# A change to a kernel

A Trainium2 kernel in Tile. Each change is traced through the code before it is run; then its result is given, and at the end why.

## The kernel

This version passes the check below. Parts that the changes do not touch are left out, as marked.

~~~python
from contextlib import ExitStack
import concourse.bass as bass
import concourse.tile as tile
from concourse import mybir
from concourse.masks import make_identity, make_upper_triangular
from concourse._compat import with_exitstack
F32 = mybir.dt.float32
F32R = mybir.dt.float32r
BF16 = mybir.dt.bfloat16
I32 = mybir.dt.int32
U32 = mybir.dt.uint32
U8 = mybir.dt.uint8
AF = mybir.ActivationFunctionType
ALU = mybir.AluOpType
AX = mybir.AxisListType
PSUM = bass.MemoryType.PSUM
# ... lines 17 to 20 left out
BINS = 16
# ... lines 22 to 55 left out
):
    nc = tc.nc
    B, N, F = out.shape
    E = h_en.shape[0]
    D = emb.shape[1]
    P = 128
    NT = N // P
    NP = B // 2
    C = 512
    NCH = N // C
    JT = C // P
    BF = B * F
    assert 2 * F == P and 2 * E == P and fc_w.shape[1] == P and B == 8 and N % C == 0 and BF == C
    const = ctx.enter_context(tc.tile_pool(name="const", bufs=1))
    dram = ctx.enter_context(tc.tile_pool(name="dram", bufs=1, space=DRAM))
    adj_pool = ctx.enter_context(tc.tile_pool(name="adj", bufs=1, side="right"))
    def cols(c, n=C):
        return slice(c * n, (c + 1) * n)
    turn = [0]
    def evacuate(dst, src):
        turn[0] ^= 1
        if turn[0]:
            nc.scalar.copy(dst, src)
        else:
            nc.vector.tensor_copy(dst, src)
    def on_diagonal(pool, w, name):
        t = pool.tile([P, P], F32, name=name)
        nc.vector.memset(t, 0.0)
        for b in range(2):
            nc.sync.dma_start(t[b * F:(b + 1) * F, b * F:(b + 1) * F], w)
        return t
# ... lines 87 to 91 left out
        return t
    def to_rows(psum, tag, bufs, tiles):
        t = psum.tile([P, C], F32, tag=tag, name=tag, bufs=bufs)
# ... lines 95 to 111 stand in the diff
        nc.gpsimd.tensor_tensor(rstd, vare, neg_half[:, :groups], ALU.pow)
        nc.vector.tensor_tensor(dst, xc, rstd[:, :, None].to_broadcast([P, groups, F]), ALU.mult)
    def grouped(a):
        return a.rearrange("p t (b f) -> p (t b) f", f=F)
    def split(pool, src, tag, bufs, shape, eng=nc.vector, pin=False):
        hi = pool.tile(shape, F32R, tag=f"{tag}h", name=f"{tag}h", bufs=bufs)
        lo = pool.tile(shape, F32R, tag=f"{tag}l", name=f"{tag}l", bufs=bufs)
        kept = tc.keep_in_program_order if pin else lambda i: i
        kept(nc.scalar.copy(hi, src))
        kept(eng.tensor_tensor(lo, src, hi.bitcast(F32) if eng is nc.gpsimd else hi, ALU.subtract))
        return hi, lo
    def mm(*args, **kw):
        tc.keep_in_program_order(nc.tensor.matmul(*args, **kw))
    def transpose(dst, src):
        tc.keep_in_program_order(nc.tensor.transpose(dst, src, ident))
    ident = const.tile([P, P], F32, name="ident")
    make_identity(nc, ident)
    ident_r = const.tile([P, P], F32R, name="ident_r")
    nc.vector.tensor_copy(ident_r, ident)
    ones = const.tile([P, P], F32, name="ones")
    nc.vector.memset(ones, 1.0)
    neg_half = const.tile([P, 32], F32, name="neg_half")
# ... lines 134 to 140 stand in the diff
    wrong = const.tile([P, 6], F32, name="wrong")
    nc.vector.memset(wrong, 0.0)
    va_scope = ExitStack()
    va = va_scope.enter_context(tc.tile_pool(name="va", bufs=1))
    hy_scope = ExitStack()
    hy = hy_scope.enter_context(tc.tile_pool(name="hy", bufs=1))
# ... lines 147 to 149 left out
    def staged(name):
        return va.tile([P, JT, P], F32, tag="x", name=name, bufs=2)
    def load_adj(t):
        tc.keep_in_program_order(nc.gpsimd.dma_start(adj[t], adj_t[t * P:(t + 1) * P, :]))
# ... lines 154 to 160 left out
    hs_hbm = dram.tile([N, HROW], F32, name="hs_hbm")
    x1_hbm = [dram.tile([P, NT, P], F32, name=f"x1_hbm{p}") for p in range(NP)]
    x2_hbm = [dram.tile([P, NT, P], F32, name=f"x2_hbm{p}") for p in range(NP - 1)]
    inv_hbm = dram.tile([P, N], F32, name="inv_hbm")
    gs_hbm = dram.tile([N, BF], F32, name="gs_hbm")
    u0_hbm = [dram.tile([P, N], F32, name=f"u0_hbm{p}") for p in range(NP)]
    u3_hbm = [dram.tile([P, N], F32, name=f"u3_hbm{p}") for p in range(NP)]
    XT, XB = 1, NP
    adj = [adj_pool.tile([P, N], F32R, name=f"adj{t}") for t in range(NT - XT)]
    hrows = {}
    def fetch_rows(t):
        if t < NT and t not in hrows:
            hrows[t] = hy.tile([P, HROW], F32, tag="hrow", name="hrow", bufs=3)
            tc.keep_in_program_order(nc.gpsimd.indirect_dma_start(
                out=hrows[t], out_offset=None, in_=hs_hbm[:],
                in_offset=bass.IndirectOffsetOnAxis(ap=order[:, t:t + 1], axis=0),
            ))
    one_hot = {}
    def slots(t, psum, tag, bufs):
        pt = psum.tile([E, P], F32, tag=tag, name="pslot", bufs=bufs)
        transpose(pt, hrows[t][:, BF + 8:])
        slot = hy.tile([P, P], BF16, tag="slot", name="slot", bufs=2)
        for i in range(2):
            nc.scalar.copy(slot[i * E:(i + 1) * E, :], pt)
        one_hot[t] = []
        for s in range(sum(n > t for n in SLOT_TILES)):
            o = hrp.tile([P, P], F32R, tag="o", name="o", bufs=17)
            if t == 0:
                tc.keep_in_program_order(
                    nc.vector.tensor_scalar(o, slot, float(s + 1), None, op0=ALU.is_equal)
                )
            else:
                far = hy.tile([P, P], BF16, tag="far", name="far", bufs=2)
                nc.scalar.activation(far, slot, AF.Abs, bias=number[:, s:s + 1])
                nc.scalar.activation(o, far, AF.Relu, bias=1.0, scale=-1.0)
            one_hot[t].append(o)
    def load_x(dst, p, c):
# ... lines 198 to 203 stand in the diff
    def parts(p, c):
        part[c] = split(va, xc.pop((p, c)), f"v{c}", 1, [P, JT, P], nc.gpsimd, p == 0)
    def products():
        deg1 = hy.tile([P, NT], F32, name="deg1")
        def degrees(g):
            du = pph.tile([P, 2, C], F32, tag="ph", name=f"du{g}", bufs=2)
            for t in range(NT):
                for i in range(2):
                    mm(
                        du[:, i, :], lhsT=ones_r, rhs=adj[t][:, cols(2 * g + i)], start=t == 0, stop=t == NT - 1
                    )
                    yield
            for i in range(2):
                c = 2 * g + i
                r = slice(c * P // NCH, (c + 1) * P // NCH)
                evacuate(deg4[r, :], du[r, i, :])
        def inverses():
# ... lines 221 to 226 left out
            nc.gpsimd.tensor_tensor(dinv, deg1, neg_half[:, :NT], ALU.pow)
            nc.vector.tensor_scalar(d1, pdc, 1.0, None, op0=ALU.max)
            nc.vector.reciprocal(deg1, deg1)
            for _ in range(8):
                yield
            for c in range(NCH):
# ... lines 233 to 236 left out
                row = va.tile([P, C], F32, tag="ut", name="inv", bufs=2)
                nc.scalar.copy(row, pt)
                nc.sync.dma_start(inv_hbm[:, cols(c)], row)
                for _ in range(4):
                    yield
        for p in range(NP):
            for g in range(2):
                own = (2 * g, 2 * g + 1)
                ug = pph.tile([P, 2, C], F32, tag="ph", name="ug", bufs=2)
                u = {c: ug[:, c % 2, :] for c in own}
                turning = inverses() if p == 0 and g == 1 else iter(())
                for t in range(NT):
                    for i in range(2):
                        for c in own:
                            mm(
                                u[c], lhsT=part[t // JT][i][:, t % JT, :], rhs=adj[t][:, cols(c)],
                                start=t == 0 and i == 0, stop=t == NT - 1 and i == 1,
                            )
# ... lines 255 to 260 stand in the diff
                            parts(p + 1, c)
                        if g == 1 and c < 2 or g == 0 and c >= 2:
                            fetch(p + 1, (c + 2) % NCH)
                for c in own:
                    ut = va.tile([P, C], F32, tag="ut", name="ut", bufs=2)
                    nc.scalar.copy(ut, u[c])
                    nc.sync.dma_start(u0_hbm[p][:, cols(c)], ut)
                if p == 0 and g == 0:
                    yield from degrees(0)
# ... lines 270 to 276 stand in the diff
        pa_scope = ExitStack()
        pa = pa_scope.enter_context(tc.tile_pool(name="pa", bufs=1))
        xs_scope = ExitStack()
        xs = xs_scope.enter_context(tc.tile_pool(name="xs", bufs=1, side="right"))
# ... lines 281 to 287 left out
        def fetch_xt(t):
            if t < NT:
                xt[t] = xs.tile([P, NP, P], F32, tag="xt", name="xt", bufs=XB)
# ... lines 291 to 293 left out
        so_scope = ExitStack()
        so = so_scope.enter_context(tc.tile_pool(name="so", bufs=1))
# ... lines 296 to 304 left out
        for s in range(BINS):
            nc.gpsimd.memset(caps[:, s:s + 1], float(P * SLOT_TILES[s]) if s < len(SLOT_TILES) else 0.0)
        tri_e = so.tile([E, E], BF16, name="tri_e")
# ... lines 308 to 320 stand in the diff
        nc.vector.memset(bd66, 0.0)
        w0t = so.tile([F, P], F32, name="w0t")
        a2 = so.tile([F, 2], F32, name="a2")
        for b in range(2):
            nc.scalar.dma_start(w0t[:, cols(b, F)], w0_t)
        for i, v in enumerate((a_node, a_gn)):
# ... lines 327 to 335 left out
        pw = pps.tile([P, 2], F32, tag="sm", name="pw", bufs=2)
        nc.tensor.matmul(pw, lhsT=w0t, rhs=a2, start=True, stop=True)
        for b in range(2):
            s = slice(b * F, (b + 1) * F)
# ... lines 340 to 342 left out
        nc.vector.tensor_reduce(deg, m_n, AX.X, ALU.add)
# ... lines 344 to 348 left out
        gt = so.tile(bins, F32, name="gt")
        nc.vector.tensor_tensor(gt, deg[:, :, None].to_broadcast(bins), i16, ALU.is_gt)
        gts = so.tile([P, BINS], F32, name="gts")
        nc.vector.tensor_reduce(gts, gt.rearrange("p t b -> p b t"), AX.X, ALU.add)
# ... lines 353 to 376 left out
        pcm = pph.tile([P, 2, C], F32, tag="ph", name="pcm", bufs=2)
# ... lines 378 to 391 left out
        wide = [P, NT, NT]
        nc.vector.tensor_tensor(
            ge, rank[:, :, None].to_broadcast(wide), over[:, None, 0:NT].to_broadcast(wide), ALU.is_gt
        )
        nc.vector.tensor_reduce(tl, ge, AX.X, ALU.add)
# ... lines 397 to 399 left out
        nc.vector.tensor_tensor(
            ge, tl[:, :, None].to_broadcast(wide), iota[:, None, 0:NT].to_broadcast(wide), ALU.is_equal
        )
        val = so.tile([P, NT, 2, NT], BF16, name="val")
        nc.vector.tensor_tensor(
            val[:, :, 0, :], ge, iota[:, 0:NT, None].to_broadcast(wide), ALU.mult
        )
        nc.vector.tensor_scalar(val[:, :, 1, :], ge, row, None, op0=ALU.mult)
        po = pps.tile([P, 2, NT], F32, tag="sm", name="po", bufs=2)
# ... lines 409 to 412 left out
                po.rearrange("p i t -> p (i t)"), lhsT=ohq,
                rhs=val[:, t].rearrange("p i t -> p (i t)"), start=t == 0, stop=t == NT - 1,
            )
# ... lines 416 to 424 stand in the diff
        G = B // 2
        for t in range(NT):
            ph = pph.tile([P, 2, C], F32, tag="ph", name="ph", bufs=2)
            for p in range(NP):
                nc.tensor.matmul(
                    ph[:, p // 2, (p % 2) * 2 * (F + 2):(p % 2 + 1) * 2 * (F + 2)], lhsT=xt[t][:, p, :],
# ... lines 431 to 433 left out
            hv = ph[:, :, 0:G * (F + 2)].rearrange("p k (g c) -> p k g c", c=F + 2)
# ... lines 435 to 440 left out
            nc.scalar.copy(st[:, BF + 8:], slot[:, t, :])
# ... lines 442 to 474 left out
        adj_end = ctx.enter_context(tc.tile_pool(name="adj_end", bufs=1, side="right"))
        adj += [adj_end.tile([P, N], F32R, name=f"adj{t}") for t in range(NT - XT, NT)]
        load_adj(len(paced) + 3)
        fetch_rows(0)
        fetch_rows(1)
# ... lines 480 to 484 left out
        pa_scope.close()
        hrp_scope = ExitStack()
        hrp = hrp_scope.enter_context(tc.tile_pool(name="hrp", bufs=1))
        ta_scope = ExitStack()
        ta = ta_scope.enter_context(tc.tile_pool(name="ta", bufs=1, side="right"))
        places["small"] = lambda shape, name: pps.tile(shape, F32, tag="sm", name=name, bufs=2)
        filler = products()
        fill(10)
# ... lines 493 to 502 left out
        pht = pps.tile([P, 2, P], F32, tag="sm", name="pht", bufs=2)
        for q in range(2):
            transpose(pht[:, q, :], he[:, 2 * q:2 * q + 2, :].rearrange("p b f -> p (b f)"))
        fill(8)
        het = ta.tile([P, 2, P], F32, name="het")
# ... lines 508 to 515 stand in the diff
        tsm = ta.tile([P, 2, G], F32, name="tsm")
        sc = ta.tile([P, 2, G], F32, name="sc")
        nc.vector.tensor_tensor(tab, agg, age[:, None, :].to_broadcast([P, G, F]), ALU.mult)
        nc.vector.tensor_reduce(sc[:, 0, :], tab, AX.X, ALU.add)
# ... lines 520 to 524 left out
        lower, upper = slice(0, E), slice(E, P)
        def stack(dst, src, name, pin):
            kept = tc.keep_in_program_order if pin else lambda i: i
            rounded = ta.tile(list(src.shape), F32R, name=name)
            kept(nc.scalar.copy(dst[lower, 0], src[lower]))
            kept(nc.scalar.copy(rounded[upper], src[upper]))
            kept(nc.scalar.copy(dst[lower, 1], src[upper]))
            kept(nc.vector.tensor_tensor(dst[upper, 0], src[lower], dst[lower, 0], ALU.subtract))
            kept(nc.vector.tensor_tensor(dst[upper, 1], src[upper], rounded[upper], ALU.subtract))
        stack(tab2.rearrange("p (k n) -> p k n", k=2), tab.rearrange("p g f -> p (g f)"), "tabr", False)
        pse = pps.tile([P, 2, 2], F32, tag="sm", name="pse", bufs=2)
        for q in range(2):
            for b in range(2):
                mm(pse[:, q, b:b + 1], lhsT=tf[:, b, q, :], rhs=av_col, start=True, stop=True)
# ... lines 539 to 542 left out
        nc.vector.tensor_reduce(
            wrong[:, 3:4], sc.rearrange("p i b -> p (i b)"), AX.X, ALU.max, apply_absolute_value=True
        )
        nc.vector.tensor_scalar(wrong[:, 2:4], wrong[:, 2:4], LIMIT, None, op0=ALU.is_gt)
        stack(ts2.rearrange("p (i k g) -> p k i g", i=2, k=2), tsm, "tsr", True)
# ... lines 548 to 553 stand in the diff
            both = split(pool, chunk(k), "v", 2, [P, JT, P])
            for j in range(JT):
                t = k * JT + j
                for i, half in enumerate(both):
                    for c in range(NCH):
                        own = plus_identity and k == c
                        ends = t == NT - 1 and i == 1
                        nc.tensor.matmul(
                            u[c], lhsT=half[:, j, :], rhs=adj[t][:, cols(c)],
                            start=t == 0 and i == 0, stop=ends and not own,
                        )
                        if own:
                            nc.tensor.matmul(
                                u[c][:, cols(j, P)], lhsT=half[:, j, :], rhs=ident_r,
# ... lines 568 to 570 left out
    with ExitStack() as pb_scope:
        pps = pb_scope.enter_context(tc.tile_pool(name="pb_ps", bufs=1, space=PSUM))
# ... lines 573 to 579 stand in the diff
            S = len(ohs)
            ps = pps.tile([P, 12, 2, B], F32, tag="ps", name="ps", bufs=1)
            for s, o in enumerate(ohs):
                mm(ps[:, s].rearrange("p i b -> p (i b)"), lhsT=o, rhs=ts2, start=True, stop=True)
            R = pl.tile([P, 13, B], F32, tag="R", name="R", bufs=2)
            nc.vector.tensor_tensor(
                R[:, 0:S], ps[:, 0:S, 0, :], hrow[:, None, BF:BF + 8].to_broadcast([P, S, B]), ALU.add
            )
            nc.vector.tensor_reduce(R[:, S], ps[:, 0:S, 1, :].rearrange("p s b -> p b s"), AX.X, ALU.add)
            nc.vector.reciprocal(R[:, 0:S + 1], R[:, 0:S + 1])
            co = pl.tile([P, 12, B], F32, tag="co", name="co", bufs=2)
            nc.vector.tensor_tensor(
# ... lines 592 to 612 stand in the diff
                nc.scalar.activation(y, z, AF.Exp, bias=-1.0)
                nc.vector.scalar_tensor_tensor(y, z, 1.0, y, op0=ALU.max, op1=ALU.min)
# ... lines 615 to 624 left out
    hrp_scope.close()
    hy_scope.close()
    pending = []
    def later(n, f):
        pending.append([n, f])
    def tick():
        for e in pending:
# ... lines 632 to 773 stand in the diff
    for p in range(2):
        nc.scalar.dma_start(xn[p], x2_hbm[p][:])
    fill(40)
    nc.scalar.dma_start(xn[2], x2_hbm[2][:])
    for _ in filler:
# ... lines 779 to 785 stand in the diff
        emb_n = cp.tile([P, NT, D], F32, name="emb_n")
        nc.scalar.dma_start(emb_n, emb.rearrange("(t p) d -> p t d", p=P))
        bias = cp.tile([P, NT, F], F32, name="bias")
        with tc.tile_pool(name="apt", bufs=1) as ap_:
            el = ap_.tile([P, N], F32R, name="el")
            er = ap_.tile([P, N], F32R, name="er")
            with tc.tile_pool(name="apt0", bufs=1) as a0:
                et = a0.tile([P, N], F32, name="et")
# ... lines 794 to 798 left out
                nc.scalar.copy(el, et)
                nc.scalar.copy(er, et)
                for part, e, rows in ((0, el, (32, 64)), (1, el, (96, 128)), (2, er, (64, 128))):
                    s = slice(*rows)
                    nc.vector.tensor_tensor(e[s, :], et[s, :], e[s, :], ALU.subtract)
# ... lines 804 to 806 left out
                nc.vector.tensor_reduce(nrm, sq, AX.X, ALU.add)
                nc.vector.tensor_reduce(wrong[:, 5:6], nrm, AX.X, ALU.max)
                nc.vector.tensor_scalar(wrong[:, 5:6], wrong[:, 5:6], SUM_LIMIT, None, op0=ALU.is_gt)
                with tc.tile_pool(name="bias_ps", bufs=1, space=PSUM) as xps:
                    nb = C // F
                    for k in range(NT // nb):
# ... lines 813 to 817 left out
                        nc.scalar.copy(bias[:, k * nb:(k + 1) * nb, :], pb)
            with tc.tile_pool(name="apt1", bufs=1) as a1, tc.tile_pool(
# ... lines 820 to 827 left out
                        pt = a1.tile([P, C], F32, tag="pt", name="pt", bufs=4)
# ... lines 829 to 846 left out
        with tc.tile_pool(name="l2", bufs=1) as lp, tc.tile_pool(name="l2_ps", bufs=1, space=PSUM) as lps:
# ... lines 848 to 854 left out
            for p in range(NP):
                u1n = lp.tile([P, NT, P], F32, tag="u1n", name=f"u1n{p}")
                u = product(lp, lps, lambda k, p=p: xn[p][:, k * JT:(k + 1) * JT, :])
                for c in range(NCH):
                    ut = lp.tile([P, C], F32, tag="ut", name="ut", bufs=1)
# ... lines 860 to 863 left out
                for c in range(NCH):
                    tiles = range(c * JT, (c + 1) * JT)
# ... lines 866 to 899 left out
    with tc.tile_pool(name="l3", bufs=1) as lp, tc.tile_pool(name="l3_ps", bufs=1, space=PSUM) as lps:
# ... lines 901 to 916 left out
        for dst, l, r in ((bd_v2, bd_2, bd_v), (bd_e2, bd_2, bd_e), (be[:, 0, :], b2c.to_broadcast([P, P]), bd_e)):
            pm = lps.tile([P, P], F32, tag="mm", name="pm", bufs=2)
            nc.tensor.matmul(pm, lhsT=l, rhs=r, start=True, stop=True)
            nc.vector.tensor_copy(dst, pm)
        pm = lps.tile([P, 1], F32, tag="mm", name="pm1", bufs=2)
# ... lines 922 to 924 left out
        def factor(c, h, w, bias):
            pr = lps.tile([P, JT, P], F32, tag="mm", name="pr", bufs=2)
            for j in range(JT):
                mm(pr[:, j, :], lhsT=h[:, cols(j, P)], rhs=w, start=True, stop=True)
            src = pr
            if bias is not None:
                src = lp.tile([P, JT, P], F32, tag="src", name="src", bufs=1)
# ... lines 932 to 946 left out
            po = lps.tile([P, JT, P], F32, tag="mm", name="po", bufs=2)
# ... lines 948 to 975 left out
                    pl = lps.tile([1, 1], F32, tag="mm", name="pl", bufs=2)
# ... lines 977 to 982 left out
        for p in range(NP):
            h_next = [None] * NCH
            for step in range(STEPS):
                last = step == STEPS - 1
                w_v, bias = (bd_v, b1) if step == 0 else (bd_v2, b1s)
                for g in range(2):
                    own = (2 * g, 2 * g + 1)
# ... lines 990 to 1053 left out
):
    nc = tc.nc
    B, N, F = x.shape
    E = h_en.shape[0]
    D = emb.shape[1]
    P = 128
    NT = N // P
    NP = B // 2
    C = 512
    NCH = N // C
    JT = C // P
    assert 2 * F == P and 2 * E == P and fc_w.shape[1] == P and B % 2 == 0 and N % C == 0
    const = ctx.enter_context(tc.tile_pool(name="const", bufs=1))
    dram = ctx.enter_context(tc.tile_pool(name="dram", bufs=1, space=DRAM))
    def cols(c, n=C):
        return slice(c * n, (c + 1) * n)
    xn = const.tile([P, NP, NT, P], F32, name="xn")
# ... lines 1071 to 1091 left out
    def on_diagonal(pool, w, name):
        t = pool.tile([P, P], F32, name=name)
        nc.vector.memset(t, 0.0)
        for b in range(2):
            nc.sync.dma_start(t[b * F:(b + 1) * F, b * F:(b + 1) * F], w)
        return t
# ... lines 1098 to 1115 left out
    def layernorm(pool, r, dst, groups=2 * JT):
        mean = pool.tile([P, groups], F32, tag="ln_m", name="ln_m", bufs=2)
        nc.vector.tensor_reduce(mean, r, AX.X, ALU.add)
        xc = pool.tile([P, groups, F], F32, tag="ln_c", name="ln_c", bufs=1)
        nc.vector.scalar_tensor_tensor(
            xc, mean[:, :, None].to_broadcast([P, groups, F]), -1.0 / F, r,
            op0=ALU.mult, op1=ALU.add,
        )
        sq = pool.tile([P, groups, F], F32, tag="ln_s", name="ln_s", bufs=1)
        nc.scalar.activation(sq, xc, AF.Square)
        var = pool.tile([P, groups], F32, tag="ln_v", name="ln_v", bufs=2)
        nc.vector.tensor_reduce(var, sq, AX.X, ALU.add)
        vare = pool.tile([P, groups], F32, tag="ln_e", name="ln_e", bufs=2)
        nc.vector.tensor_scalar(vare, var, 1.0 / F, EPS, op0=ALU.mult, op1=ALU.add)
        rstd = pool.tile([P, groups], F32, tag="ln_r", name="ln_r", bufs=2)
        nc.gpsimd.tensor_tensor(rstd, vare, neg_half[:, :groups], ALU.pow)
        nc.vector.tensor_tensor(dst, xc, rstd[:, :, None].to_broadcast([P, groups, F]), ALU.mult)
    def grouped(a):
        return a.rearrange("p t (b f) -> p (t b) f", f=F)
    with ExitStack() as l0:
        c0 = l0.enter_context(tc.tile_pool(name="c0", bufs=1))
        bd_w = on_diagonal(c0, w0, "bd_w")
        bd_ind = on_diagonal(c0, w_ind, "bd_ind")
        fcb_col = column(c0, fc_b, "fcb_col", 1)
        av_col = column(c0, av, "av_col", 1)
        fcz = c0.tile([P, 2, P], F32, name="fcz")
        nc.vector.memset(fcz, 0.0)
        avz = c0.tile([P, 2, 2, P], F32, name="avz")
# ... lines 1144 to 1149 left out
        with ExitStack() as hy:
            keep = hy.enter_context(tc.tile_pool(name="keep", bufs=1))
            h_t, gn_b, c_t, half_ge, neg_ha, one_a = ([] for _ in range(6))
            with tc.tile_pool(name="pre", bufs=1) as pre, tc.tile_pool(
                name="pre_ps", bufs=2, space=PSUM
            ) as pps:
# ... lines 1156 to 1169 left out
                for p in range(NP):
# ... lines 1171 to 1180 left out
                    for c in range(NCH):
                        tiles = range(c * JT, (c + 1) * JT)
                        pt = to_rows(pps, "tr", 2, [xn[:, p, t, :] for t in tiles])
                        evacuate(x_t[:, cols(c)], pt)
                        ph = pps.tile([P, C], F32, tag="mm", name="ph", bufs=4)
                        nc.tensor.matmul(ph, lhsT=bd_w, rhs=x_t[:, cols(c)], start=True, stop=True)
                        evacuate(ht[:, cols(c)], ph)
                        pn = pps.tile([P, C], F32, tag="mm", name="pn", bufs=4)
# ... lines 1189 to 1194 left out
                        pg = pps.tile([P, C], F32, tag="mm", name="pg", bufs=4)
                        nc.tensor.matmul(pg, lhsT=bd_gn, rhs=ht[:, cols(c)], start=True, stop=True)
                        evacuate(gb[:, cols(c)], pg)
                        psc = pps.tile([P, C], F32, tag="mm", name="psc", bufs=4)
# ... lines 1199 to 1210 left out
                    for c in range(NCH):
                        tiles = range(c * JT, (c + 1) * JT)
# ... lines 1213 to 1243 left out
                    pf = pps.tile([P, 2, E], F32, tag="sm", name="pf")
# ... lines 1245 to 1264 left out
                    wide = [P, NT * 2, E]
# ... lines 1266 to 1271 left out
                    for c in range(NCH):
                        tiles = range(c * JT, (c + 1) * JT)
# ... lines 1274 to 1278 left out
            with tc.tile_pool(name="edge", bufs=1) as ep, tc.tile_pool(
# ... lines 1280 to 1321 left out
        adj_pool = ctx.enter_context(tc.tile_pool(name="adj", bufs=1, side="right"))
        adj = []
# ... lines 1324 to 1328 left out
        def product(psum, lhs, plus_identity=False):
            u = [psum.tile([P, C], F32, tag=f"u{c}", name=f"u{c}", bufs=1) for c in range(NCH)]
            for t in range(NT):
                for c in range(NCH):
                    own = plus_identity and t // JT == c
# ... lines 1334 to 1343 left out
        dinv = const.tile([P, NT], F32, name="dinv")
        with tc.tile_pool(name="deg_b", bufs=1) as dbp:
            inv_deg = dbp.tile([P, N], F32, name="inv_deg")
            with tc.tile_pool(name="deg", bufs=1) as dp, tc.tile_pool(
                name="deg_ps", bufs=2, space=PSUM
            ) as dps:
                part = dp.tile([P, N], F32, name="part")
# ... lines 1351 to 1353 left out
                for c in range(NCH):
                    pd = dps.tile([P, C], F32, tag="pd", name="pd")
# ... lines 1356 to 1367 left out
            with tc.tile_pool(name="mix", bufs=1) as mp, tc.tile_pool(
                name="mix_ps", bufs=1, space=PSUM
            ) as mps:
                for p in range(NP):
                    u = product(mps, lambda t, p=p: xn[:, p, t, :])
                    for c in range(NCH):
                        gt = mp.tile([P, C], F32, tag="gt", name="gt", bufs=2)
                        nc.sync.dma_start(gt, g_hbm[p][:, cols(c)])
                        ut = mp.tile([P, C], F32, tag="ut", name="ut", bufs=2)
                        nc.scalar.copy(ut, u[c])
                        pi = mps.tile([P, C], F32, tag="mm", name="pi", bufs=4)
                        nc.tensor.matmul(pi, lhsT=bd_ind, rhs=ut, start=True, stop=True)
                        ind = mp.tile([P, C], F32, tag="ind", name="ind", bufs=2)
                        nc.vector.tensor_tensor(ind, pi, inv_deg[:, cols(c)], ALU.mult)
                        tt = []
                        for b in range(2):
                            for k, src in enumerate((ind, gt)):
                                pf = mps.tile([P, C], F32, tag="mm", name="pf", bufs=4)
                                nc.tensor.matmul(pf, lhsT=fcz[:, b, :], rhs=src, start=True, stop=True)
                                t1 = mp.tile([P, C], F32, tag="t1", name="t1", bufs=4)
                                nc.scalar.activation(t1, pf, AF.Tanh, bias=fcb_col)
                                tt.append((b, k, t1))
                        pd = mps.tile([P, C], F32, tag="mm", name="pd", bufs=4)
                        for i, (b, k, t1) in enumerate(tt):
                            nc.tensor.matmul(pd, lhsT=avz[:, b, k, :], rhs=t1, start=i == 0, stop=i == 3)
                        th = mp.tile([P, C], F32, tag="th", name="th", bufs=1)
# ... lines 1394 to 1402 left out
    with tc.tile_pool(name="l1", bufs=1) as lp, tc.tile_pool(name="l1_ps", bufs=1, space=PSUM) as lps:
        bd_w1 = on_diagonal(lp, w1_t, "bd_w1")
        for p in range(NP):
# ... lines 1406 to 1410 left out
            for c in range(NCH):
                ut = lp.tile([P, C], F32, tag="ut", name="ut", bufs=3)
                evacuate(ut, u[c])
                po = lps.tile([P, JT, P], F32, tag="mm", name="po", bufs=4)
# ... lines 1415 to 1424 left out
    with tc.tile_pool(name="l2c", bufs=1) as cp:
# ... lines 1426 to 1428 left out
        with tc.tile_pool(name="apt", bufs=1) as ap_:
# ... lines 1430 to 1434 left out
            with tc.tile_pool(name="max_ps", bufs=1, space=PSUM) as xps:
                rmax = ap_.tile([P, NT], F32, name="rmax")
                for t in range(NT):
                    part = ap_.tile([P, 2], F32, tag="part", name="part", bufs=2)
# ... lines 1439 to 1462 left out
            with tc.tile_pool(name="apt_ps", bufs=1, space=PSUM) as aps:
# ... lines 1464 to 1469 left out
                        pt = ap_.tile([P, C], F32, tag="pt", name="pt", bufs=4)
# ... lines 1471 to 1490 left out
        with tc.tile_pool(name="l2", bufs=1) as lp, tc.tile_pool(name="l2_ps", bufs=1, space=PSUM) as lps:
# ... lines 1492 to 1502 left out
                    ut = lp.tile([P, C], F32, tag="ut", name="ut", bufs=1)
# ... lines 1504 to 1543 left out
    with tc.tile_pool(name="l3", bufs=1) as lp, tc.tile_pool(name="l3_ps", bufs=1, space=PSUM) as lps:
# ... lines 1545 to 1569 left out
                        ut = lp.tile([P, C], F32, tag="ut", name="ut", bufs=2)
# ... lines 1571 to 1574 left out
                        ph = lps.tile([P, C], F32, tag="mm", name="ph", bufs=4)
# ... lines 1576 to 1579 left out
                        po = lps.tile([P, JT, P], F32, tag="mm", name="po", bufs=4)
# ... lines 1581 to 1622 left out
    B, N, F = a["x"].shape
    xt = a["x"].reshape(B // 2, 2, N // 128, 128, F).transpose(2, 1, 4, 0, 3).reshape(N // 128, 2 * F, B // 2, 128)
    xn = a["x"].reshape(B // 2, 2, N // 512, 4, 128, F).transpose(0, 2, 4, 3, 1, 5)
    xn = xn.reshape(B // 2, N // 512, 128, 4, 2 * F)
# ... lines 1627 to 1668 left out
~~~

## The check

Each version is built for the chip and then run in the instruction-level simulator with its race detector on. The run must end, and the outputs must be finite and agree with the reference within bounds. A version can fail by a data race, a semaphore race, a deadlock, NaN or inf, wrong values, a read of memory that it has not written, or a refusal by the build. The simulator fills memory that was never written with NaN and refuses most reads of bytes that still belong to an earlier tile. Tile gives a tile its slot at its first write; tiles of one tag take their slots in the order in which the code first writes them, while other ready work may be reordered; a deadlock over slots is found when the kernel is built.

## Change 1, to the kernel above

~~~diff
--- before.py
+++ after.py
@@ -95,17 +95,21 @@
         for j, a in enumerate(tiles):
             nc.tensor.transpose(t[:, cols(j, P)], a, ident)
         return t
-    def layernorm(pool, r, dst, groups=2 * JT):
-        mean = pool.tile([P, groups], F32, tag="ln_m", name="ln_m", bufs=2)
-        nc.vector.tensor_reduce(mean, r, AX.X, ALU.add)
+    def layernorm(pool, r, dst, groups=2 * JT, centred=False):
         xc = pool.tile([P, groups, F], F32, tag="ln_c", name="ln_c", bufs=1)
-        nc.vector.scalar_tensor_tensor(
-            xc, mean[:, :, None].to_broadcast([P, groups, F]), -1.0 / F, r,
-            op0=ALU.mult, op1=ALU.add,
-        )
-        nc.scalar.activation(r, xc, AF.Square)
+        if centred:
+            squares, xc = xc, r
+        else:
+            mean = pool.tile([P, groups], F32, tag="ln_m", name="ln_m", bufs=2)
+            nc.vector.tensor_reduce(mean, r, AX.X, ALU.add)
+            nc.vector.scalar_tensor_tensor(
+                xc, mean[:, :, None].to_broadcast([P, groups, F]), -1.0 / F, r,
+                op0=ALU.mult, op1=ALU.add,
+            )
+            squares = r
+        nc.scalar.activation(squares, xc, AF.Square)
         var = pool.tile([P, groups], F32, tag="ln_v", name="ln_v", bufs=2)
-        nc.vector.tensor_reduce(var, r, AX.X, ALU.add)
+        nc.vector.tensor_reduce(var, squares, AX.X, ALU.add)
         vare = pool.tile([P, groups], F32, tag="ln_e", name="ln_e", bufs=2)
         nc.vector.tensor_scalar(vare, var, 1.0 / F, EPS, op0=ALU.mult, op1=ALU.add)
         rstd = pool.tile([P, groups], F32, tag="ln_r", name="ln_r", bufs=2)
@@ -134,7 +138,7 @@
     nc.vector.memset(neg_half, -0.5)
     dinv = const.tile([P, NT], F32, name="dinv")
     fcav = const.tile([P, 2, 2, P], F32, name="fcav")
-    fcz, avz = fcav[:, 0], fcav[:, 1]
+    fc2, av2 = fcav[:, 0, 0], fcav[:, 0, 1, 0:F]
     bd_ind = const.tile([P, P], F32, name="bd_ind")
     fcb_col = const.tile([P, 1], F32, name="fcb_col")
     av_col = const.tile([P, 1], F32, name="av_col")
@@ -198,6 +202,7 @@
         nc.sync.dma_start(dst, x_n[p, c])
     places = {}
     xc, part = {}, {}
+    mixed, free = set(), set()
     def fetch(p, c):
         xc[p, c] = staged("xc")
         load_x(xc[p, c], p, c)
@@ -255,6 +260,8 @@
                             if t > 1:
                                 next(turning, None)
                             yield
+                    if p == NP - 1 and g == 1 and t % JT == JT - 1:
+                        first_parts(t // JT, free)
                     if p + 1 < NP and t % JT == JT - 1:
                         c = t // JT
                         if g == 1:
@@ -270,7 +277,12 @@
                     yield from degrees(1)
     def fill(n):
         for _ in range(n):
-            next(filler, None)
+            if next(filler, None) == "wait":
+                break
+    def first_parts(c, where):
+        where.add(c)
+        if c in mixed and c in free:
+            l1_parts(0, c)
     ph_scope = ExitStack()
     pph = ph_scope.enter_context(tc.tile_pool(name="ph", bufs=1, space=PSUM))
     with tc.tile_pool(name="pa_ps", bufs=1, space=PSUM) as pps:
@@ -308,13 +320,11 @@
         make_upper_triangular(nc, tri_e, 1.0, diag=True)
         for dst, v in ((fcb_col, fc_b), (av_col, av)):
             nc.gpsimd.dma_start(dst, v.rearrange("(n o) -> n o", o=1))
-        for t in (fcz, bd_ind):
-            nc.gpsimd.memset(t, 0.0)
+        nc.gpsimd.memset(bd_ind, 0.0)
         for b in range(2):
             s = slice(b * F, (b + 1) * F)
-            nc.gpsimd.dma_start(fcz[s, b, :], fc_w)
+            nc.gpsimd.dma_start(fc2[s, :], fc_w)
             nc.gpsimd.dma_start(bd_ind[s, s], w_ind)
-        nc.gpsimd.memset(avz, 0.0)
         age = hy.tile([P, F], F32, name="age")
         nc.gpsimd.dma_start(age, bass.AP(tensor=a_ge.tensor, offset=a_ge.offset, ap=[[0, P], [1, F]]))
         bd66 = pa.tile([P, 2, F + 2], F32, name="bd66")
@@ -416,9 +426,7 @@
         olo = so.tile([P, NT], F32, name="olo")
         nc.vector.tensor_copy(olo, po[:, 1, :])
         nc.vector.scalar_tensor_tensor(order, po[:, 0, :], float(P), olo, op0=ALU.mult, op1=ALU.add)
-        for b in range(2):
-            s = slice(b * F, (b + 1) * F)
-            nc.vector.tensor_copy(avz[:, b, s], av_col.to_broadcast([P, F]))
+        nc.vector.tensor_copy(av2, av_col.to_broadcast([P, F]))
         so_scope.close()
         seen = pa.tile([P, NT, B, 2], F32, name="seen")
         pagg = pps.tile([P, C], F32, tag="agg", name="pagg", bufs=1)
@@ -508,8 +516,9 @@
         nc.scalar.copy(het, pht)
         tf = ta.tile([P, 2, 2, P], F32, name="tf")
         for b in range(2):
+            s = slice(b * F, (b + 1) * F)
             pf = pps.tile([P, 2, P], F32, tag="sm", name="pf", bufs=2)
-            mm(pf, lhsT=fcz[:, b, :], rhs=het, start=True, stop=True)
+            mm(pf, lhsT=fc2[s, :], rhs=het[s], start=True, stop=True)
             nc.scalar.activation(tf[:, b], pf, AF.Tanh, bias=fcb_col)
         fill(8)
         tab = ta.tile([P, G, F], F32, name="tab")
@@ -548,6 +557,8 @@
         slots(0, pps, "sm", 2)
         fill(6)
         ta_scope.close()
+    mix_scope = ExitStack()
+    mp0 = mix_scope.enter_context(tc.tile_pool(name="mix0", bufs=1, side="right"))
     def product(pool, psum, chunk, plus_identity=False):
         u = [psum.tile([P, C], F32, tag=f"u{c}", name=f"u{c}", bufs=1) for c in range(NCH)]
         for k in range(NCH):
@@ -573,7 +584,9 @@
         places["small"] = lambda shape, name: pps.tile(shape, F32, tag="mm", name=name, bufs=3)
         pl = pb_scope.enter_context(tc.tile_pool(name="pl", bufs=1))
         def begin(t):
-            fetch_rows(t + 2)
+            k = tiles.index(t)
+            for ahead in tiles[k + 2:k + 3]:
+                fetch_rows(ahead)
             hrow = hrows.pop(t)
             both = split(hrp, hrow[:, 0:BF], "hr", 2, [P, BF], nc.vector if t == 0 else nc.gpsimd, t == 0)
             ohs = one_hot.pop(t)
@@ -592,21 +605,22 @@
                 co[:, 0:S], ps[:, 0:S, 1, :], R[:, S:S + 1, :].to_broadcast([P, S, B]), ALU.mult
             )
             return S, both, ohs, R, co
+        tiles = [*range(NT - 2), NT - 1, NT - 2]
         now = begin(0)
-        slots(1, pps, "mm", 3)
-        for t in range(NT):
+        slots(tiles[1], pps, "mm", 3)
+        for k, t in enumerate(tiles):
             S, both, ohs, R, co = now
             acc = pl.tile([P, B, F], F32, tag="acc", name="acc", bufs=2)
             for s in range(S):
                 pz = pps.tile([P, C], F32, tag="mm", name="pz", bufs=3)
                 for i, (l, r) in enumerate(((ident_r, both[0]), (ident_r, both[1]), (ohs[s], tab2))):
                     mm(pz, lhsT=l, rhs=r, start=i == 0, stop=i == 2)
-                if s == 0 and t + 1 < NT:
+                if s == 0 and k + 1 < NT:
                     fill(3)
-                    now = begin(t + 1)
-                fill(7)
-                if s == max(0, S - 5) and t + 2 < NT:
-                    slots(t + 2, pps, "mm", 3)
+                    now = begin(tiles[k + 1])
+                fill(5)
+                if s == max(0, S - 5) and k + 2 < NT:
+                    slots(tiles[k + 2], pps, "mm", 3)
                 z = pz.rearrange("p (b f) -> p b f", f=F)
                 nc.vector.tensor_tensor(z, z, R[:, s, :, None].to_broadcast([P, B, F]), ALU.mult)
                 y = pl.tile([P, B, F], F32, tag="y", name="y", bufs=3)
@@ -632,142 +646,159 @@
             e[0] -= 1
         while pending and pending[0][0] <= 0:
             pending.pop(0)[1]()
-    mix_scope = ExitStack()
+    lp_scope = ExitStack()
+    lp = lp_scope.enter_context(tc.tile_pool(name="l1", bufs=1))
     mp = mix_scope.enter_context(tc.tile_pool(name="mix", bufs=1, side="right"))
-    inv_row = mp.tile([P, N], F32, name="inv_row")
-    nc.scalar.dma_start(inv_row, inv_hbm[:])
     lps_scope = ExitStack()
     lps = lps_scope.enter_context(tc.tile_pool(name="l1_ps", bufs=1, space=PSUM))
+    bd_w1 = on_diagonal(lp, w1_t, "bd_w1")
+    w1_m = lp.tile([P, 1], F32, name="w1_m")
+    nc.vector.tensor_reduce(w1_m, bd_w1, AX.X, ALU.add)
+    nc.vector.tensor_scalar(w1_m, w1_m, 1.0 / F, None, op0=ALU.mult)
+    for b in range(2):
+        s = slice(b * F, (b + 1) * F)
+        nc.vector.tensor_scalar(bd_w1[s, s], bd_w1[s, s], w1_m[s], None, op0=ALU.subtract)
     def wide(c):
         return slice(c * JT, (c + 1) * JT)
-    gts, inds, tts = {}, {}, {}
-    def mix_parts(i):
+    uts, invs, gts, inds, tts, rs = {}, {}, {}, {}, {}, {}
+    steps = NP * NCH
+    def mix_load(i):
+        if i < steps:
+            p, c = divmod(i, NCH)
+            uts[i] = mp0.tile([P, C], F32, tag="ut0", name="ut0", bufs=2)
+            nc.sync.dma_start(uts[i], u0_hbm[p][:, cols(c)])
+            invs[i] = mp0.tile([P, C], F32, tag="inv0", name="inv0", bufs=2)
+            nc.sync.dma_start(invs[i], inv_hbm[:, cols(c)])
+    def mix_ind(i):
+        pi = lps.tile([P, C], F32, tag="mm", name="pi", bufs=4)
+        mm(pi, lhsT=bd_ind, rhs=uts.pop(i), start=True, stop=True)
+        inds[i] = mp.tile([P, C], F32, tag="ind", name="ind", bufs=3)
+        nc.vector.tensor_tensor(inds[i], pi, invs.pop(i), ALU.mult)
+    def mix_g(i):
         p, c = divmod(i, NCH)
         gn = mp.tile([P, JT, P], F32, tag="gn", name="gn", bufs=2)
         nc.sync.dma_start(
             gn, gs_hbm[c * C:(c + 1) * C, p * P:(p + 1) * P].rearrange("(t p) f -> p t f", p=P)
         )
-        ut = mp.tile([P, C], F32, tag="ut0", name="ut0", bufs=2)
-        nc.sync.dma_start(ut, u0_hbm[p][:, cols(c)])
-        pi = lps.tile([P, C], F32, tag="mm", name="pi", bufs=4)
-        mm(pi, lhsT=bd_ind, rhs=ut, start=True, stop=True)
-        inds[i] = mp.tile([P, C], F32, tag="ind", name="ind", bufs=2)
-        nc.vector.tensor_tensor(inds[i], pi, inv_row[:, cols(c)], ALU.mult)
+        rs[i] = mp.tile([P, JT, P], F32, tag="r", name="r", bufs=2)
+        load_x(rs[i], p, c)
         pg = lps.tile([P, C], F32, tag="mm", name="pg", bufs=4)
         for j in range(JT):
             transpose(pg[:, cols(j, P)], gn[:, j, :])
         gts[i] = mp.tile([P, C], F32, tag="gt", name="gt", bufs=2)
         nc.scalar.activation(gts[i], pg, AF.Identity, bias=-1.0)
+        nc.gpsimd.tensor_tensor(rs[i], rs[i], gn, ALU.add)
     def mix_scores(i):
-        tts[i] = []
-        for b in range(2):
-            t1 = []
-            for src in (inds[i], gts[i]):
+        t1 = []
+        for src in (inds[i], gts[i]):
+            for b in range(2):
+                s = slice(b * F, (b + 1) * F)
                 pf = lps.tile([P, C], F32, tag="mm", name="pf", bufs=4)
-                mm(pf, lhsT=fcz[:, b, :], rhs=src, start=True, stop=True)
+                mm(pf, lhsT=fc2[s, :], rhs=src[s, :], start=True, stop=True)
                 t1.append(mp.tile([P, C], F32, tag="t1", name="t1", bufs=4))
                 nc.scalar.activation(t1[-1], pf, AF.Tanh, bias=fcb_col)
-            nc.gpsimd.tensor_tensor(t1[0], t1[0], t1[1], ALU.subtract)
-            tts[i].append(t1[0])
+        for b in range(2):
+            nc.gpsimd.tensor_tensor(t1[b], t1[b], t1[2 + b], ALU.subtract)
+        tts[i] = t1[0:2]
+        nc.gpsimd.tensor_tensor(inds[i], inds[i], gts[i], ALU.subtract)
     def mix_weigh(i):
         pd = lps.tile([P, C], F32, tag="mm", name="pd", bufs=4)
         for b in range(2):
-            mm(pd, lhsT=avz[:, b, :], rhs=tts[i][b], start=b == 0, stop=b == 1)
+            mm(pd[b * F:(b + 1) * F, :], lhsT=av2, rhs=tts[i][b], start=True, stop=True)
         th = mp.tile([P, C], F32, tag="th", name="th", bufs=1)
         nc.scalar.activation(th, pd, AF.Tanh, scale=0.5)
-        ind, gt = inds[i], gts[i]
-        nc.vector.tensor_tensor(ind, ind, gt, ALU.subtract)
-        nc.vector.scalar_tensor_tensor(ind, th, 1.0, ind, op0=ALU.add, op1=ALU.mult)
-        nc.vector.scalar_tensor_tensor(ind, ind, 0.5, gt, op0=ALU.mult, op1=ALU.add)
+        nc.vector.scalar_tensor_tensor(inds[i], th, 1.0, inds[i], op0=ALU.add, op1=ALU.mult)
     def mix_end(i):
         p, c = divmod(i, NCH)
-        r = mp.tile([P, JT, P], F32, tag="r", name="r", bufs=2)
-        load_x(r, p, c)
+        r = rs.pop(i)
         pt = lps.tile([P, C], F32, tag="mm", name="pt", bufs=4)
         for j in range(JT):
             transpose(pt[:, cols(j, P)], inds[i][:, cols(j, P)])
-        nc.vector.tensor_tensor(r, pt.rearrange("p (t f) -> p t f", f=P), r, ALU.add)
+        nc.vector.scalar_tensor_tensor(
+            r, pt.rearrange("p (t f) -> p t f", f=P), 0.5, r, op0=ALU.mult, op1=ALU.add
+        )
         layernorm(mp, grouped(r), grouped(r))
         nc.sync.dma_start(x1_hbm[p][:, wide(c), :], r)
+        if p == 0:
+            first_parts(c, mixed)
     def l1_parts(p, c):
-        y = lp.tile([P, JT, P], F32, tag="y", name="y", bufs=2)
+        y = staged("y")
         nc.sync.dma_start(y, x1_hbm[p][:, wide(c), :])
-        nc.vector.tensor_tensor(y, y, dinv[:, wide(c), None].to_broadcast([P, JT, P]), ALU.mult)
-        part[c] = split(lp, y, f"v{c}", 1, [P, JT, P])
+        nc.gpsimd.tensor_tensor(y, y, dinv[:, wide(c), None].to_broadcast([P, JT, P]), ALU.mult)
+        part[p, c] = split(va, y, f"v{c}", 1, [P, JT, P])
     def l1_end(p, c, ut):
         po = lps.tile([P, JT, P], F32, tag="mm", name="po", bufs=4)
         for j in range(JT):
             mm(po[:, j, :], lhsT=ut[:, cols(j, P)], rhs=bd_w1, start=True, stop=True)
-        x1 = lp.tile([P, JT, P], F32, tag="y", name="x1", bufs=2)
+        x1 = staged("x1")
         nc.sync.dma_start(x1, x1_hbm[p][:, wide(c), :])
         r = lp.tile([P, JT, P], F32, tag="r", name="r", bufs=2)
         nc.vector.tensor_tensor(r, po, dinv[:, wide(c), None].to_broadcast([P, JT, P]), ALU.mult)
         nc.gpsimd.tensor_tensor(r, r, x1, ALU.add)
         if p == NP - 1:
-            layernorm(lp, grouped(r), grouped(xn[p][:, wide(c), :]))
+            layernorm(lp, grouped(r), grouped(xn[p][:, wide(c), :]), centred=True)
         else:
-            layernorm(lp, grouped(r), grouped(r))
+            layernorm(lp, grouped(r), grouped(r), centred=True)
             nc.sync.dma_start(x2_hbm[p][:, wide(c), :], r)
     def layer1(p):
         for g in range(2):
             own = (2 * g, 2 * g + 1)
-            ug = pph.tile([P, 2, C], F32, tag="ph", name="u1", bufs=2)
-            u = {c: ug[:, c % 2, :] for c in own}
+            ug = None
             for t in range(NT):
+                while (p, t // JT) not in part:
+                    yield "wait"
+                if ug is None:
+                    ug = pph.tile([P, 2, C], F32, tag="ph", name="u1", bufs=2)
+                    u = {c: ug[:, c % 2, :] for c in own}
                 for i in range(2):
                     for c in own:
                         end = t == NT - 1 and i == 1
+                        half = part[p, t // JT][i][:, t % JT, :]
                         mm(
-                            u[c], lhsT=part[t // JT][i][:, t % JT, :], rhs=adj[t][:, cols(c)],
+                            u[c], lhsT=half, rhs=adj[t][:, cols(c)],
                             start=t == 0 and i == 0, stop=end and t // JT != c,
                         )
                         tick()
                         yield
                         if t // JT == c:
-                            mm(
-                                u[c][:, cols(t % JT, P)], lhsT=part[c][i][:, t % JT, :], rhs=ident_r,
-                                start=False, stop=end,
-                            )
+                            mm(u[c][:, cols(t % JT, P)], lhsT=half, rhs=ident_r, start=False, stop=end)
                             tick()
                             yield
                 if g == 1 and p + 1 < NP and t % JT == JT - 1:
                     l1_parts(p + 1, t // JT)
             for k, c in enumerate(own):
-                ut = lp.tile([P, C], F32, tag="ut", name="ut", bufs=2)
-                if k == 0:
-                    nc.scalar.copy(ut, u[c])
-                else:
-                    nc.vector.tensor_copy(ut, u[c])
+                ut = va.tile([P, C], F32, tag="ut", name="ut", bufs=2)
+                nc.scalar.copy(ut, u[c])
                 later(6 + 8 * k, lambda p=p, c=c, ut=ut: l1_end(p, c, ut))
     def all_pairs():
+        yield from remaining
         for p in range(NP):
             yield from layer1(p)
-    fill(36)
-    steps = NP * NCH
+    remaining = filler
+    filler = all_pairs()
+    mix_load(0)
+    mix_load(1)
+    fill(24)
+    mix_ind(0)
+    fill(12)
+    mix_g(0)
+    fill(4)
     for i in range(steps + 1):
-        k = 10 if i > NCH else 8
-        if i < steps:
-            mix_parts(i)
-            fill(k)
-        if i > 0:
-            mix_weigh(i - 1)
-            fill(k)
+        k = 9 if i > NCH else 8
         if i < steps:
             mix_scores(i)
             fill(k)
         if i > 0:
             mix_end(i - 1)
             fill(k)
-        if i == NCH:
-            for _ in filler:
-                pass
-            va_scope.close()
-            l1_scope = ExitStack()
-            lp = l1_scope.enter_context(tc.tile_pool(name="l1", bufs=1))
-            bd_w1 = on_diagonal(lp, w1_t, "bd_w1")
-            for c in range(NCH):
-                l1_parts(0, c)
-            filler = all_pairs()
+        if i + 1 < steps:
+            mix_load(i + 2)
+            mix_ind(i + 1)
+            mix_g(i + 1)
+            fill(k)
+        if i < steps:
+            mix_weigh(i)
+            fill(k)
     mix_scope.close()
     xnp = ctx.enter_context(tc.tile_pool(name="xnp", bufs=1, side="right"))
     xn = [xnp.tile([P, NT, P], F32, name=f"xn{p}") for p in range(NP)]
@@ -779,7 +810,8 @@
         pass
     while pending:
         tick()
-    l1_scope.close()
+    lp_scope.close()
+    va_scope.close()
     lps_scope.close()
     ph_scope.close()
     with tc.tile_pool(name="l2c", bufs=1) as cp:
~~~

### Trace

**Step 1. Hunks in order.**
- `layernorm` gains `centred`, which swaps the roles of `r` and the `ln_c` tile.
- `fcz, avz` become `fc2 = fcav[:, 0, 0]` ([128,128]) and `av2 = fcav[:, 0, 1, 0:F]` ([128,64]).
- Sets `mixed` and `free` and `first_parts` are new. `fill` stops on "wait".
- The zero fills of `fcz` and `avz` go, and their writers change.
- The `tf` matmuls contract 64 rows.
- Pool `mix0` opens on the right before the row phase.
- Rows run in order 0..13, 15, 14, with `fill(5)` for `fill(7)`.
- The mix is split into load, ind, g, scores, weigh and end. Layer 1 uses `va` tags `x`, `ut` and `v{c}`, and starts chunk by chunk.
- Scopes close `lp`, then `va`.

**Step 2. fc2 and av2.** Does any read reach unwritten bytes of `fcav`? `nc.gpsimd.dma_start(fc2[s, :], fc_w)` writes rows 0-63 and 64-127 over all 128 columns. `tensor_copy(av2, av_col.to_broadcast([P, F]))` writes all of `av2`. The reads shown are `fc2[s, :]` and `av2`, so both are covered. The old zero half contributed nothing to the product, so contracting `src[s, :]` alone gives the same sum.

**Step 3. Array tiles.** `lhsT=fc2[s, :], rhs=src[s, :]` both start at partition 0 or 64, as the row tile demands. The Trainium skill's PSUM page says two row tiles must not write one bank together. Each `pf` is 2 KiB (1 KiB for `tf`, padded to a bank) with its own slot, and a slot is reused only after the ACT read. In `mix_weigh` the two matmuls use all 128 rows and write partitions 0-63 and 64-127 of one bank. Those are different column tiles, which that page allows, and `first_mm` clears only the written quadrants. Nothing collides.

**Step 4. Mix arithmetic.** The old value was x + gt + 0.5(th+1)(ind-gt), with gt = gᵀ-1. Now `rs` holds x+gn and `mix_end` adds 0.5·pt. The result is larger by exactly 1 everywhere, and `layernorm` subtracts the mean of each 64-group, so it vanishes. The list `t1` is [ind0, ind1, gt0, gt1], and `t1[b]-t1[2+b]` pairs correctly. `inds -= gts` stands after the four matmuls that read both tiles. GpSimd sees only SBUF operands here.

**Step 5. Centred norm.** Row k of `bd_w1` has 64 nonzeros, so sum/64 is its block mean. It is subtracted only in `[s, s]`, and scalar and block share start partitions. Every output group of `po` then has zero mean, and a per-row `dinv` keeps it so. `x1` is itself a norm result without gain. The sum is centred up to rounding. Squares go to the `ln_c` tile and `r` survives for `dst`.

**Step 6. Slots of the mix.** Trip 0 is scores(0), load(2), ind(1), g(1), weigh(0). Trip 1 is scores(1), end(0), load(3), ind(2), g(2), weigh(1). `ut0` and `inv0`: load(2) comes after ind(0) consumed its pair, leaving two live. `r`: rs[2] comes after end(0), leaving two live. `ind`: at most two live of 3. `t1`: weigh(i) precedes scores(i+1). At i = 15 no load or g is made, and i = 16 does only end(15). No tag needs a slot held by later code.

**Step 7. Slots in va.** `staged` has 2 slots. The last `xc` is consumed by `parts(3, c)` during p=2, g=1, before any `free` entry. Each `y` and `x1` is consumed at once. The `ut` tiles of layer 1 are used after 6 and 14 ticks, while the next pair comes 80 matmuls later. `v{c}` is rewritten only after `first_parts(t // JT, free)`, placed behind the last p=3, g=1 matmul on that chunk. Each c enters each set once, so `l1_parts(0, c)` runs once.

**Step 8. Are u0 and inv in DRAM before they are loaded?** `products` yields 64 per (p, g) plus 32+32 for degrees, 576 in all. u0[1] g=0 is written past yield 256, and load(4) falls in trip 2, after 40+24+32+16 = 112 further fills. So 145 yields before the mix suffice for this load. The seen fills give 32+45+5·ΣS. With S at least 1 per tile and plainly more at tile 0, this is met; the later loads are looser.

**Step 9. Is x1 written before `l1_parts(p+1, c)`?** No guard covers this. Layer 1 yields 80 per g, so `l1_parts(1, 0)` runs on its 97th step and needs mix_end(4) in trip 5. If products ended very early, layer 1 would halt at 64 for chunk 3. After mix_end(3), trip 4 gives 24 and scores(5) gives 9, which is 97: one step too soon.

That needs about 104 or fewer product yields left at the mix, so ΣS near 79 or more. `SLOT_TILES` is left out. The 17 `o` slots, with room for 12 at tile 0, leave about 5 for tile 1, so the sum is likely 40 to 60. Then products last until about trip 4 to 7 and `l1_parts(1, 0)` falls well after trip 5. Afterwards layer 1 needs 160 steps per pair while four trips give 144, so the mix gains on it from pair to pair.

**Step 10. Waits.** `fill` breaks on "wait", and `mix_end` comes outside the generator, so progress is made. After the loop all chunks are mixed, and products run first through `remaining`, so the drain loop ends.

**Step 11. Row order.** begin(tiles[k]) fetches tiles[k+2], and slots(tiles[k+2]) follows begin(tiles[k+1]). For k=13, slots takes 14, fetched in begin(13) at k=13 (`tiles[15]`). Three `hrow` slots suffice. `tiles` is assigned before the first call. The body lines that store rows are left out.

**Step 12. Space.** Mix phase: va 24 KiB, l1 about 7, mix0+mix 38, against the old 40+30.5, so it shrinks. Row phase gains 8192 bytes. Visible bytes: adj 131072, mix0 8192, va 24576, hrp 16896, hy about 11100, pl about 11840, const about 4400, deg4 perhaps 2048. That is about 210100 of about 212800. It fits narrowly, with some allocations unseen. PSUM in the mix is 4+4 banks. The right stack closes mix, then mix0, and the left closes lp, then va.

**Step 13. Weighing.** No certain fault was found. The riskiest access is the `x1_hbm[p + 1]` read, closed only by pacing (the step counts through `fill(k)`). Next is the row-phase space. The forecast is a pass.

Verdict before the run: it passes the check (chance of passing: 75 in 100).

### Result

The version produced NaN or inf.

~~~text
NonfiniteError: x2_hbm2_117 has 131072 nan elements, 50%
~~~

## Trying a fix

The message names `x2_hbm[2]`: 131072 of its 128·16·128 elements, eight of sixteen node tiles' worth. `fill(40)` is followed by `nc.scalar.dma_start(xn[2], x2_hbm[2][:])`, which reads all four chunks, while `l1_end` stores each chunk only 6 or 14 ticks after its group of 80 matmuls. With pair 2's second group unfinished, chunks 2 and 3 are unwritten: exactly half. The change set this off by removing the forced drain at `i == NCH`, halting at "wait" and cutting `fill(7)` to `fill(5)`, so layer 1 is further behind. The repair must tie each load to its four stores. Waiting at the load needs no pacing estimate and keeps the remaining work behind it. The read of `x1_hbm[p + 1]` in `layer1` has the same unguarded form, so it is guarded too.

~~~diff
--- before.py
+++ after.py
@@ -203,5 +203,5 @@
     places = {}
     xc, part = {}, {}
-    mixed, free = set(), set()
+    mixed, free, ended, stored = set(), set(), set(), set()
     def fetch(p, c):
         xc[p, c] = staged("xc")
@@ -720,4 +720,5 @@
         layernorm(mp, grouped(r), grouped(r))
         nc.sync.dma_start(x1_hbm[p][:, wide(c), :], r)
+        ended.add((p, c))
         if p == 0:
             first_parts(c, mixed)
@@ -741,4 +742,5 @@
             layernorm(lp, grouped(r), grouped(r), centred=True)
             nc.sync.dma_start(x2_hbm[p][:, wide(c), :], r)
+            stored.add((p, c))
     def layer1(p):
         for g in range(2):
@@ -766,4 +768,6 @@
                             yield
                 if g == 1 and p + 1 < NP and t % JT == JT - 1:
+                    while (p + 1, t // JT) not in ended:
+                        yield "wait"
                     l1_parts(p + 1, t // JT)
             for k, c in enumerate(own):
@@ -803,8 +807,8 @@
     xnp = ctx.enter_context(tc.tile_pool(name="xnp", bufs=1, side="right"))
     xn = [xnp.tile([P, NT, P], F32, name=f"xn{p}") for p in range(NP)]
-    for p in range(2):
+    for p in range(NP - 1):
+        while any((p, c) not in stored for c in range(NCH)):
+            fill(1)
         nc.scalar.dma_start(xn[p], x2_hbm[p][:])
-    fill(40)
-    nc.scalar.dma_start(xn[2], x2_hbm[2][:])
     for _ in filler:
         pass
~~~

Each load of `x2_hbm[p]` now follows its four stores in program order. The loop must end: every mix chunk is complete by then, and pair 3 supplies more ticks than pair 2's pending ends need. The guard on `x1_hbm` only waits where the old order would read unwritten data. No tile is added, so space is unchanged. The remaining risk is a hidden fault in pair 3 or in layers 2 and 3; the build and the simulation up to the failing load appear to have got past the rest. Chance of passing: 86 in 100.

The patched version passed the check.

The pass confirms that loads issued behind their four stores cure the fault; it was not run on a chip. No excess order is added: pair 3 still overlaps the last load, and only the fixed `fill(40)` is given up. The try was wrong to count the halt at "wait" among the triggers: the last chunk of pair 0 is mixed by trip 4 with 460 fills still to come, so layer 1 halted at 64 would still reach 524 steps, above the 494 needed. The guard on `x1_hbm[p + 1]` was not tested alone and is not shown to be needed. `mix_load` still reads `u0_hbm` and `inv_hbm` on pacing alone and could take the same guard.

## Why change 1 failed

Tile orders accesses as the code issues them, so a read issued before its write does not wait for it. Before the change, the passing kernel protected this load by pacing: after the drain in trip 4, trips 5 to 16 gave 11·40+20 = 460 yields and `fill(40)` made 500, against the 494 needed. A chip would be harmed too: the load would copy whatever HBM held there.

The trace in hindsight. No step visited `fill(40)` and the `x2_hbm` load behind it. These lines are unchanged context outside the diff, but the change replaced the pacing they relied on.

The fills up to the load are 40 before the loop, 548 in it and 40 after, 628 in all. With 494 needed for layer 1, at most 134 product yields may be left over. Step 9 guessed ΣS at 40 to 60; with step 8's seen fills (32+45+5·ΣS of 576), that leaves 199 to 299, so the trace's own estimate predicts the failure. The true number left over rests on `SLOT_TILES` and on any fills in left-out lines. The trace asked whether the mix stays ahead of layer 1, never whether layer 1 reaches its stores before their reader.

Step 8 calls the loads after `load(4)` looser, which is false for `load(6)`: it follows 176 fills and needs yield 321, so it needs the same 145. Step 13 named the wrong access as riskiest, and its forecast of a pass was wrong. The patched version guards the `x1_hbm[p + 1]` read as well, but no run showed that read to fail. The space total of step 12 rests on partly unseen sizes and proves nothing.

To carry over. When a change alters what a paced generator must finish, or how many steps it is given, recount the steps before every access that relies on that pacing, including unchanged ones, or make the access wait until its writes have been issued.
